# A change to a kernel

A Trainium2 kernel in raw Bass. Each change is traced through the code before it is run; then its result is given, and at the end why.

## The inputs

From the reference program:

~~~python
kernel_name = 'mk_vit_tower_d2_tok_img768_r4_accd10'
~~~

The reference program's inputs, by name, type and shape:

~~~text
x: float32 [4, 3, 224, 224]
L0_tok_conv_w: float32 [192, 3, 4, 4]
L0_tok_conv_b: float32 [192]
L0_tok_k_w: float32 [96, 192]
L0_tok_k_b: float32 [96]
L0_tok_v_w: float32 [96, 192]
L0_tok_v_b: float32 [96]
L0_tok_q_w: float32 [96, 192]
L0_tok_q_b: float32 [96]
L0_tok_proj_w: float32 [192, 96]
L0_tok_proj_b: float32 [192]
L0_attn_Wq: float32 [192, 64]
L0_attn_Wk: float32 [192, 64]
L0_attn_Wv: float32 [192, 192]
L0_attn_Wf: float32 [192, 64]
L0_attn_bf: float32 [64]
L0_attn_Wo: float32 [192, 192]
L0_attn_gamma: float32 [192]
L0_attn_beta: float32 [192]
L0_ffn_w1: float32 [192, 96]
L0_ffn_b1: float32 [96]
L0_ffn_w2: float32 [96, 8]
L0_ffn_b2: float32 [8]
L0_ffn_down_w: float32 [8, 192, 256]
L0_ffn_down_b: float32 [8, 256]
L0_ffn_up_w: float32 [8, 256, 192]
L0_ffn_gamma: float32 [192]
L0_ffn_beta: float32 [192]
L1_attn_w_qkv: float32 [576, 192]
L1_attn_w_proj: float32 [192, 192]
L1_attn_b_proj: float32 [192]
L1_ffn_w_in: float32 [1024, 192]
L1_ffn_g_in: float32 [192]
L1_ffn_w_out: float32 [192, 512]
L1_ffn_g_out: float32 [512]
~~~

## The kernel

This version passes the check below. Parts that the changes do not touch are left out, as marked.

~~~python
from contextlib import ExitStack
import concourse.bass as bass
from concourse import mybir
F32 = mybir.dt.float32
F32R = mybir.dt.float32r
BF16 = mybir.dt.bfloat16
U32 = mybir.dt.uint32
I32 = mybir.dt.int32
ACT = mybir.ActivationFunctionType
ALU = mybir.AluOpType
AX = mybir.AxisListType
B = 4
TOK = 3136
D = 192
KC = 96
T = 112
TPI = TOK // T
NT = B * TPI
CH = 448
TPC = CH // T
CPI = TOK // CH
NC = B * CPI
X1 = 49
# ... lines 24 to 33 stand in the diff
REGION = TOK * B + CH
NTILE = 2 * TOK * B // CH + E - 1
ROWS = E * REGION + (E - 1) * CH
def allocator(nc, ctx, held=None):
    def sb(name, shape, dt=F32):
        return ctx.enter_context(nc.sbuf_tensor(name, shape, dt))
    def ps(name, shape, dt=F32):
        return ctx.enter_context(nc.psum_tensor(name, shape, dt))
    def sem(name):
        s = ctx.enter_context(nc.semaphore(name))
        if held is not None:
            held.append(s)
        return s
    return sb, ps, sem
def mixer_phase(nc, ins, h, bns, eye, held):
    with ExitStack() as ctx:
        sb, ps, sem = allocator(nc, ctx, held)
        conv = sb("conv", [KC, 2, X1])
        wqkv = sb("wqkv", [KC, 3, 2, 96])
        bqkv = sb("bqkv", [1, 3, 96])
        projT = sb("projT", [96, D + 1])
# ... lines 55 to 72 stand in the diff
        rden = sb("rden", [T, TPC, 1])
        pscore = [ps(f"pscore{i}", [128, 2, 512]) for i in range(2)]
        ppre = [ps(f"ppre{i}", [T, 512]) for i in range(2)]
# ... lines 76 to 82 stand in the diff
        folded = sem("folded")
        y_mm = sem("y_mm")
        y_out = sem("y_out")
        pre_mm = sem("pre_mm")
        pre_max = sem("pre_max")
        max_ready = sem("max_ready")
        shift_mm = sem("shift_mm")
        y_shifted = sem("y_shifted")
        scores = sem("scores")
        exped = sem("exped")
        pv = sem("pv")
        o_out = sem("o_out")
        proj_mm = sem("proj_mm")
        proj_out = sem("proj_out")
# ... lines 97 to 102 stand in the diff
            sp.dma_start(conv[:], ins["conv"]).then_inc(w_in, 16)
            sp.dma_start(wqkv[:], ins["wqkv"]).then_inc(w_in, 16)
            sp.dma_start(bqkv[:], ins["bqkv"]).then_inc(w_in, 16)
            sp.dma_start(projT[:], ins["projT"]).then_inc(w_in, 16)
            sp.dma_start(projb[:], ins["projb"]).then_inc(w_in, 16)
# ... lines 108 to 138 stand in the diff
                for j in range(SLOTS):
                    act.wait_ge(scores, g * SLOTS + j + 1)
                    if j >= 3:
                        act.wait_ge(pv, g * SLOTS + j - 2)
                    elif j == 0 and not (isinstance(g, int) and g == 0):
                        act.wait_ge(pv, g * SLOTS)
                    if j < SLOTS - 1:
                        nc.scalar.activation(prob[j % 3][:, :, :], pscore[j % 2][:, :, 0:CH],
                                             ACT.Exp).then_inc(exped, 1)
# ... lines 148 to 155 stand in the diff
                slots(g)
        @block.tensor
        def _(pe):
            pe.wait_ge(w_in, 16 * 7)
            for i in range(3):
                for c in range(2):
                    pe.matmul(pmisc[0:96, i * 64:i * 64 + X1], wqkv[:, i, c, :], conv[:, c, :],
                              start=(c == 0), stop=False)
                pe.matmul(pmisc[0:96, i * 64:i * 64 + X1], bqkv[:, i, :], e48[:, 0:X1],
                          start=False, stop=True).then_inc(fold_mm, 1)
            pe.wait_ge(folded, 5)
            pe.matmul(ppre[0][0:X1, 0:XS], wT[:, 0, 0:X1], wT[:, 1, 0:XS], start=True, stop=True).then_inc(fold_mm, 1)
            pe.matmul(pout[:, 0:D + 1], wT[:, 2, :], projT[:], start=True, stop=False)
# ... lines 169 to 211 stand in the diff
                    pe.wait_ge(o_out, g)
                if j < SLOTS - 1:
                    for i in range(2):
                        mm = pe.matmul(pout[i * LO:(i + 1) * LO, 0:CH], xkey[b % 2][:, 2 * j + i, :],
                                       prob[j % 3][:, i, :], start=(j == 0), stop=(i == 1 and j == SLOTS - 2),
                                       tile_position=(0, i * LO))
                else:
                    mm = pe.matmul(pout[0:LO, 0:CH], xkey[b % 2][:, 2 * j, :], prob[j % 3][:, 0, :],
                                   start=False, stop=True, tile_position=(0, 0))
                mm.then_inc(pv, 1)
            def project(g, r):
                for i in range(2):
                    q = 2 * r + i
# ... lines 225 to 274 stand in the diff
        @block.vector
# ... lines 276 to 282 stand in the diff
            nc.vector.tensor_copy(wT[:, 1:3, 0:X1],
                                  pmisc[0:96, 64:192].rearrange("p (i c) -> p i c", i=2)[:, :, 0:X1]).then_inc(folded, 1)
            nc.vector.tensor_copy(wT[:, 1, LO:XS], pmisc[0:96, 64:64 + X1]).then_inc(folded, 1)
            nc.vector.tensor_copy(wT[:, 2, LO:XS], pmisc[0:96, 128:128 + X1]).then_inc(folded, 1)
            dve.wait_ge(fold_mm, 5)
            nc.vector.tensor_copy(A2[0:X1, :], ppre[0][0:X1, 0:XS]).then_inc(folded, 1)
# ... lines 289 to 312 stand in the diff
                    dve.wait_ge(scores, g * SLOTS)
# ... lines 314 to 322 stand in the diff
                nc.vector.reciprocal(rden[:, 2 * r:2 * r + 2, :], two[:, :, D:D + 1]).then_inc(proj_rden, 1)
                dve.wait_ge(proj_rden, 2 * g + r + 1)
                for i in range(2):
                    nc.vector.tensor_scalar(h[:, g * TPC + 2 * r + i, :], two[:, i, 0:D], rden[:, 2 * r + i, :], None,
                                            ALU.mult).then_inc(proj_out, 1)
# ... lines 328 to 343 stand in the diff
                    take_projected(g - 1, 0)
# ... lines 345 to 358 stand in the diff
            dve.wait_ge(proj_out, 4 * NC)
            take_stats(NC - 1)
def inverse_root(nc, dve, link, out, var, root, t):
    link(nc.vector.reciprocal(root, root))
    link(nc.vector.tensor_tensor(t, root, root, ALU.mult))
    link(nc.vector.tensor_tensor(t, t, var, ALU.mult))
    link(nc.vector.tensor_scalar(t, t, -0.5, 1.5, ALU.mult, ALU.add))
    return nc.vector.tensor_tensor(out, root, t, ALU.mult)
def finish_stats(nc, name, bns, mean, rstd, vtok, eps, held=(), own=None):
    with ExitStack() as ctx:
        sb, ps, sem = allocator(nc, ctx, own)
# ... lines 370 to 372 left out
        done = sem(f"stats_{name}")
        ready = sem(f"var_{name}_ready")
        rooted = sem(f"root_{name}_ready")
        block = ctx.enter_context(nc.Block())
        if held:
            @block.sync
# ... lines 379 to 381 left out
        @block.scalar
# ... lines 383 to 386 left out
        @block.vector
        def _(dve):
            nc.vector.tensor_tensor(mean[:], bns[:, :, 1], bns[:, :, 4], ALU.add).then_inc(done, 1)
            nc.vector.tensor_tensor(dif[:], bns[:, :, 1], bns[:, :, 4], ALU.subtract).then_inc(done, 1)
            nc.vector.tensor_tensor(var[:], bns[:, :, 2], bns[:, :, 5], ALU.add).then_inc(done, 1)
            dve.wait_ge(done, 3)
            nc.vector.tensor_scalar(mean[:], mean[:], 0.5, None, ALU.mult).then_inc(done, 1)
            nc.vector.scalar_tensor_tensor(dif[:], dif[:], D / 4, dif[:], ALU.mult, ALU.mult).then_inc(done, 1)
            dve.wait_ge(done, 5)
            nc.vector.tensor_tensor(var[:], var[:], dif[:], ALU.add).then_inc(done, 1)
            dve.wait_ge(done, 6)
            nc.vector.tensor_scalar(vtok[:], var[:], 1.0 / D, None, ALU.mult).then_inc(done, 1)
            dve.wait_ge(done, 7)
            nc.vector.tensor_scalar(var[:], vtok[:], eps, None, ALU.add).then_inc(ready, 1)
            count = [7]
            def link(ins):
                count[0] = count[0] + 1
                ins.then_inc(done, 1)
                dve.wait_ge(done, count[0])
# ... lines 406 to 408 left out
def retention_phase(nc, ins, h, bns, mean, rstd, eye, held):
    M = 64
    V1 = D + 1
    with ExitStack() as ctx:
        sb, ps, sem = allocator(nc, ctx, held)
# ... lines 414 to 429 left out
        xT = sb("xT2", [KC, 2, CH])
# ... lines 431 to 458 left out
        S = {n: sem(f"{n}_2") for n in names}
        block = ctx.enter_context(nc.Block())
# ... lines 461 to 473 left out
            def chunk(g, first=False):
                if not first:
                    pool.wait_ge(S["rst_out"], g)
                pool.wait_ge(S["agg_out"], g + 1)
                nc.gpsimd.tensor_tensor(veps[:], agg[:, :, 1], eps5[:], ALU.add).then_inc(S["poolc"], 1)
                pool.wait_ge(S["poolc"], g + 1)
                nc.gpsimd.tensor_tensor(rst[:], veps[:], mhalf[:], ALU.pow).then_inc(S["rst_out"], 1)
# ... lines 481 to 484 left out
        def _(pe):
# ... lines 486 to 501 left out
            def project(g):
                pe.wait_ge(S["xT_out"], g + 1)
                for dst, w, done in ((pff, wff, "ff_mm"), (pqk, wqk, "qk_mm")):
                    for c in range(2):
                        mm = pe.matmul(dst[:, 0:CH], w[:, c, :], xT[:, c, :], start=(c == 0), stop=(c == 1))
                    mm.then_inc(S[done], 1)
# ... lines 508 to 525 left out
            def attend(g, reset, first):
# ... lines 527 to 531 left out
                for q in range(TPC):
# ... lines 533 to 535 left out
                    pe.matmul(pst[:, 0:V1], ktok[:, q, :], vt[:, q, :], start=(reset and q == 0), stop=True,
                              skip_group_check=True).then_inc(S["st_mm"], 1)
                    mm = pe.matmul(num, at[:, q, :], vt[:, q, :], start=True, stop=(reset and q == 0),
                                   skip_group_check=True)
                    if not (reset and q == 0):
                        mm = pe.matmul(num, qt[:, q * T:(q + 1) * T], snap[:, q, :], start=False, stop=True,
                                       skip_group_check=True)
# ... lines 543 to 559 left out
            def chunk(g, reset=False, first=False, last=False):
                weights(g)
                if not last:
                    transpose_x(g + 1)
                attend(g, reset, first)
                if not last:
                    project(g + 1)
                transpose_n(g)
                if not last:
                    values(g + 1)
                wo_out(g, last)
# ... lines 571 to 585 left out
        def _(act):
            nc.scalar.preload_act_table_set("natural_log_exp_and_others")
            act.wait_ge(S["w_ready"], 10)
            def take_n(g):
                act.wait_ge(S["ntr_mm"], g + 1)
                nc.scalar.copy(nT[:, :, :], ptr[:, :, 0:CH]).then_inc(S["nT_out"], 1)
# ... lines 592 to 607 left out
            def chunk(g, last=False):
                act.wait_ge(S["ktr_mm"], g + 1)
                nc.scalar.copy(ktok[:, :, 0:M],
                               pff[0:T, 0:TPC * 128].rearrange("p (q m) -> p q m", q=TPC)[:, :, 0:M]).then_inc(
                    S["ktok_out"], 1)
                for q in range(TPC):
                    act.wait_ge(S["st_mm"], g * TPC + q + 1)
                    nc.scalar.copy(snap[:, (q + 1) % TPC, :], pst[:, 0:V1]).then_inc(S["snap_out"], 1)
                if not last:
                    gate_and_values(g + 1)
                else:
                    take_n(g)
# ... lines 620 to 624 left out
        def _(dve):
# ... lines 626 to 646 left out
            def take_x(g):
                dve.wait_ge(S["xtr_mm"], g + 1)
                nc.vector.tensor_copy(xT[:, :, :], ptr[:, :, 0:CH]).then_inc(S["xT_out"], 1)
# ... lines 650 to 680 left out
            def scan(g, reset, sums=None):
                dve.wait_ge(S["gate_out"], 2 * g + 2)
                nc.vector.tensor_tensor_scan(cum[:], ones[:], gate[:], 0.0 if reset else tail[:],
                                             ALU.mult, ALU.subtract).then_inc(S["dvec"], 1)
# ... lines 685 to 713 left out
            def chunk(g, reset_next=False, first=False, last=False, enter=True):
                if not first:
                    dve.wait_ge(S["h_out"], g)
                dve.wait_ge(S["at_mm"], g + 1)
                nc.vector.tensor_tensor(at[:, :, :], pat[:, 0:CH].rearrange("p (q t) -> p q t", q=TPC),
                                        mask[:, :].unsqueeze(1).broadcast_to([T, TPC, T]), ALU.mult).then_inc(S["at_out"], 1)
                if not last:
                    take_x(g + 1)
                if not first:
                    add_bias(g - 1)
                if enter:
                    normalise(g + 2)
                if not first:
                    dve.wait_ge(S["bias_out"], g)
                    nc.vector.tensor_copy(spare[:], eye[0:T, 0:1])
                    take_stats(g - 1)
                sums_out(g)
                if not last:
                    gate_in(g + 1)
                    elu_in(g + 1)
                sums_stats(g)
                if last:
                    sums_aggr(g)
                else:
                    scan(g + 1, reset_next, g)
                    q_and_k(g + 1)
                add_out(g)
# ... lines 741 to 765 left out
        sb, ps, sem = allocator(nc, ctx)
# ... lines 767 to 783 left out
def route_phase(nc, ins, h, mean, rstd, eye, weights, gate, slot, shift, tile_e, tile_r, rows_in):
    down, uph, upl = weights
    G3 = 3
    with ExitStack() as ctx:
        sb, ps, sem = allocator(nc, ctx)
# ... lines 789 to 793 left out
        before = sb("before3", [T, T])
# ... lines 795 to 813 left out
        run = sb("run3", [T, E])
# ... lines 815 to 819 left out
        more = sb("more3", [T, E, TOK * B // CH])
# ... lines 821 to 835 left out
        S = {n: sem(f"{n}_3") for n in names}
        stage_in = [sem(f"stage{i}_in_3") for i in range(2)]
        scattered = [sem(f"scattered{i}_3") for i in range(G3)]
        block = ctx.enter_context(nc.Block())
# ... lines 840 to 886 left out
            def chunk(g, i, n, first=False, last=False, enter=True):
                if not first:
                    pool.wait_ge(S["begun"], g)
                pool.wait_ge(S["idx_out"], g + 1)
                nc.gpsimd.tensor_tensor(spare[:], ones[:, 0:1], ones[:, 0:1], ALU.mult).then_inc(S["begun"], 1)
                for q in range(TPC):
                    for k in range(2):
                        nc.gpsimd.indirect_dma_start(
                            rows_in, bass.IndirectOffsetOnAxis(ap=idx[i][:, 2 * q + k:2 * q + k + 1], axis=0),
                            xn[i][:, q, :], None).then_inc(scattered[i], 16)
# ... lines 897 to 900 left out
        def _(pe):
# ... lines 902 to 923 left out
            def logits(g):
                pe.wait_ge(S["r1_out"], g + 1)
                for q in range(TPC):
                    mm = pe.matmul(plg[:, q * E:(q + 1) * E], r1[:, q * T:(q + 1) * T], w2[:], start=True, stop=True,
                                   skip_group_check=True)
                mm.then_inc(S["lg_mm"], 1)
            def rank(g):
# ... lines 931 to 933 left out
                pe.matmul(out[:, 1:TPC + 1, :], ones[:], sel[:, 0:1, :].broadcast_to([T, TPC, E]), start=True, stop=False,
                          skip_group_check=True)
                pe.matmul(out[:, 1:TPC, :], before[:], sel[:, 1:TPC, :], start=False, stop=False, skip_group_check=True)
                for q in range(1, TPC):
                    mm = pe.matmul(out[:, q + 1:TPC + 1, :], ones[:],
                                   sel[:, q:q + 1, :].broadcast_to([T, TPC - q, E]), start=False, stop=(q == TPC - 1),
                                   skip_group_check=True)
                mm.then_inc(S["rank_mm"], 1)
            def chunk(g, i, n, first=False, last=False, enter=True):
                if not last:
                    front(g + 1)
                    transposes(xn[(i + 1) % 3])
                rank(g)
                if not last:
                    router(g + 1)
                    logits(g + 1)
# ... lines 950 to 972 left out
            def chunk(g, i, n, first=False, last=False, enter=True):
                if not last:
                    take_x(g + 1)
                    take_r1(g + 1)
                    take_ex(g + 1)
                if first:
                    high(1)
                    high(2)
                if last:
                    high(3)
                    high(4)
# ... lines 984 to 990 left out
        def _(dve):
# ... lines 992 to 1052 left out
            def split_low(n):
# ... lines 1054 to 1059 left out
                else:
                    rows = slice(0, 64 if n == 2 else 128)
                    nc.vector.tensor_tensor(lo[rows], src[rows], hi[rows].bitcast(F32),
                                            ALU.subtract).then_inc(S["split"], 1)
            def chunk(g, i, n, first=False, last=False, enter=True):
                link, count = linker(g)
                choose(g, link)
                if not last:
                    take_low(g + 1)
                gates(g, link)
                places(g, i, link)
                if not last:
                    softmax_head(g + 1)
                if enter:
                    normalise(g + 2, (i + 2) % 3, n + (1 if i else 0))
                if first:
                    split_low(1)
                    split_low(2)
# ... lines 1078 to 1114 left out
def tile_phase(nc, ins, eye, weights, slot, place, shift, tile_e, tile_r, rows_in, rows_out):
    down, uph, upl = weights
    with ExitStack() as ctx:
        sb, ps, sem = allocator(nc, ctx)
# ... lines 1119 to 1131 left out
        py = [ps(f"py3_{i}", [T, 2, 512]) for i in range(2)]
        names = ("w_in", "xtr_mm", "xT_out", "xL_out", "down_mm", "z_out", "zl_out", "up_mm", "y_out", "dvec")
        S = {n: sem(f"{n}_3b") for n in names}
        x_in = [sem(f"x_in{i}_3b") for i in range(2)]
        y_store = [sem(f"y_store{i}_3b") for i in range(2)]
        wd_in = [sem(f"wd_in{i}_3b") for i in range(2)]
        block = ctx.enter_context(nc.Block())
# ... lines 1139 to 1146 left out
        def after(t, n):
            return not isinstance(t, int) or t >= n
        @block.sync
        def _(sp):
            sp.dma_start(downb[:], ins["downb"]).then_inc(S["w_in"], 16)
            def rows(ap, t):
# ... lines 1153 to 1178 left out
        def _(pe):
# ... lines 1180 to 1201 left out
            def up(t, i):
# ... lines 1203 to 1206 left out
                for q in range(TPC):
                    cols = slice(q * T, (q + 1) * T)
                    for m in range(2):
                        for n, (zz, w) in enumerate(((zh, uph), (zl, uph), (zh, upl))):
                            mm = pe.matmul(py[i][:, q // 2, (q % 2) * D:(q % 2 + 1) * D], zz[i][m][:, cols],
                                           w[:, bass.ds(2 * e + m, 1), :], start=(m + n == 0), stop=(m + n == 3),
                                           skip_group_check=True)
# ... lines 1214 to 1269 left out
        def _(dve):
# ... lines 1271 to 1275 left out
            def take_y(t, i, n):
                if not isinstance(t, int) or t >= 2:
                    dve.wait_ge(y_store[i], 16 * n)
                for pair in range(2):
                    dve.wait_ge(S["up_mm"], 2 * t + pair + 1)
                    nc.vector.tensor_copy(yb[i][:, 2 * pair:2 * pair + 2, :].rearrange("p q d -> p (q d)"),
                                          py[i][:, pair, 0:2 * D]).then_inc(S["y_out"], 1)
# ... lines 1283 to 1306 left out
def linear_attention_phase(nc, ins, h, bns, mean, rstd, eye, gate, place, rows_out):
# ... lines 1308 to 1310 left out
    with ExitStack() as ctx:
        sb, ps, sem = allocator(nc, ctx)
# ... lines 1313 to 1339 left out
        xh = sb("xh4", [128, 2, CH], F32R)
        xl = sb("xl4", [128, CH], F32R)
# ... lines 1342 to 1361 left out
        S = {n: sem(f"{n}_4") for n in names}
        gathered = [sem(f"gathered{i}_4") for i in range(2)]
        block = ctx.enter_context(nc.Block())
# ... lines 1365 to 1415 left out
        def _(pe):
# ... lines 1417 to 1450 left out
            def map_out(b, c):
                for r in range(2):
                    n = b * PAIRS + 2 * c + r
                    pe.wait_ge(S["h_out"], n + 1)
                    for i in range(2):
# ... lines 1456 to 1458 left out
                        mm = pe.matmul(dst, xTB[:, ts], wimg[0:RB + 1, 1, :], start=False, stop=True,
                                       skip_group_check=True)
# ... lines 1461 to 1667 left out
                    nc.vector.tensor_copy(wh[:, :, dst], wT[:, :, src]).then_inc(S["split"], 1)
# ... lines 1669 to 1706 left out
def bit_ffn_phase(nc, ins, h, bns, mean, rstd, var, eye, out):
    HID = 512
    MAGIC = 12582912.0
    with ExitStack() as ctx:
        sb, ps, sem = allocator(nc, ctx)
# ... lines 1712 to 1728 left out
        xq = sb("xq5", [T, TPC, D], BF16)
        xT = sb("xT5", [KC, 2, CH], BF16)
# ... lines 1731 to 1755 left out
        S = {n: sem(f"{n}_5") for n in names}
        block = ctx.enter_context(nc.Block())
# ... lines 1758 to 1760 left out
        def _(sp):
# ... lines 1762 to 1764 left out
            def store(g):
                sp.wait_ge(S["o_out"], 2 * g + 2)
                sp.dma_start(out_t[:, bass.ds(g * TPC, TPC), :], ho[:]).then_inc(S["stored"], 16)
# ... lines 1768 to 1771 left out
        def _(pool):
# ... lines 1773 to 1777 left out
            def weigh(g, pair):
                for q in (2 * pair, 2 * pair + 1):
                    if g:
                        pool.wait_ge(S["yr_out"], g)
                    pool.wait_ge(S["y_out"], g * TPC + q + 1)
# ... lines 1783 to 1791 left out
        def _(pe):
# ... lines 1793 to 1806 left out
            def into(g, q):
                if g * TPC + q >= 2:
                    pe.wait_ge(S["y_out"], g * TPC + q - 1)
# ... lines 1810 to 1822 left out
            def enter(g):
# ... lines 1824 to 1826 left out
            def outof(g, pair):
                if 2 * g + pair:
                    pe.wait_ge(S["o_out"], 2 * g + pair)
# ... lines 1830 to 1854 left out
        def _(act):
# ... lines 1856 to 1859 left out
            def take_x(g):
                act.wait_ge(S["xtr_mm"], g + 1)
                nc.scalar.copy(xT[:, :, :], pxt[:, :, :]).then_inc(S["xT_out"], 1)
# ... lines 1863 to 1866 left out
            def squares(g, q):
# ... lines 1868 to 1871 left out
                act.wait_ge(S["y_out"], g * TPC + q + 1)
# ... lines 1873 to 1878 left out
            def take_y(g):
                for half in range(2):
                    act.wait_ge(S["ytr_mm"], 2 * g + half + 1)
                    nc.scalar.copy(yT[:, 2 * half:2 * half + 2, :],
                                   pyt[:, half, 0:2 * CH].rearrange("p (k c) -> p k c", k=2)).then_inc(S["yT_out"], 1)
# ... lines 1884 to 1905 left out
        def _(dve):
# ... lines 1907 to 1912 left out
            def largest_in(g):
                dve.wait_ge(S["xg_out"], g + 1)
                nc.vector.tensor_reduce(am[:], xg[:], AX.X, ALU.max, apply_absolute_value=True).then_inc(S["am_out"], 1)
# ... lines 1916 to 1934 left out
            nc.vector.tensor_reduce(wsum[:, 1:2], wout[:], AX.XY, ALU.add, apply_absolute_value=True).then_inc(S["wc"], 1)
# ... lines 1936 to 1952 left out
            def quant_in(g):
# ... lines 1954 to 1965 left out
                nc.vector.tensor_scalar(xq[:], xr[:], MAGIC, None, ALU.subtract).then_inc(S["xq_out"], 1)
            def gated(g, q):
# ... lines 1968 to 1971 left out
                nc.vector.scalar_tensor_tensor(y[:, q, :], pup[q % 2][0:T], dx[g % 2][:, q:q + 1], sg[q % 2][:],
                                               ALU.mult, ALU.mult).then_inc(S["y_out"], 1)
# ... lines 1974 to 1985 left out
            def quant_y(g):
# ... lines 1987 to 1990 left out
                if g:
                    dve.wait_ge(S["o_out"], 2 * g)
# ... lines 1993 to 2001 left out
            def result(g, pair):
# ... lines 2003 to 2010 left out
                st.then_inc(S["o_out"], 1)
# ... lines 2012 to 2037 left out
        sb, ps, sem = allocator(nc, ctx)
# ... lines 2039 to 2052 left out
def kernel(**inputs):
    import numpy as np
    import concourse.bacc as bacc
    from concourse.bass_utils import run_bass_kernel_spmd as run
    f = {k: np.ascontiguousarray(v) for k, v in inputs.items()}
    lay = {}
    x = f["x"].reshape(B, 3, 56, 4, 56, 4).transpose(0, 1, 3, 5, 2, 4).reshape(B, 48, TOK)
    x1 = np.ones((B, X1, TOK), np.float32)
# ... lines 2061 to 2067 stand in the diff
    conv[:, 48] = f["L0_tok_conv_b"]
    lay["conv"] = conv.reshape(2, KC, X1).transpose(1, 0, 2)
    w = np.stack([f["L0_tok_q_w"].T, f["L0_tok_k_w"].T, f["L0_tok_v_w"].T])
    lay["wqkv"] = w.reshape(3, 2, KC, 96).transpose(2, 0, 1, 3)
    lay["bqkv"] = np.stack([f["L0_tok_q_b"], f["L0_tok_k_b"], f["L0_tok_v_b"]])[None]
    projT = np.zeros((96, D + 1), np.float32)
    projT[:, 0:D] = f["L0_tok_proj_w"].T
    lay["projT"] = projT
    projb = np.ones((1, D + 1), np.float32)
    projb[0, 0:D] = f["L0_tok_proj_b"]
    lay["projb"] = projb
    e48 = np.zeros((1, 128), np.float32)
    e48[0, 48] = e48[0, LO + 48] = 1.0
    lay["e48"] = e48
    lay["eye"] = np.eye(128, dtype=np.float32)
    def pieces(w, n=2):
        return w.reshape(n, w.shape[0] // n, -1).transpose(1, 0, 2)
    lay["wqk"] = pieces(np.concatenate([f["L0_attn_Wq"], f["L0_attn_Wk"]], 1))
    lay["wff"] = pieces(np.concatenate([f["L0_attn_Wf"], f["L0_attn_Wf"]], 1))
    lay["bff"] = np.concatenate([f["L0_attn_bf"], f["L0_attn_bf"]])[:, None]
# ... lines 2088 to 2091 left out
    lay["sgn"] = np.repeat(np.float32([1.0, -1.0]), 64)[:, None]
    lay["mask"] = np.triu(np.ones((T, T), np.float32))
    E = 8
    def parts(w):
        return np.stack([w[0:128], np.concatenate([w[128:D], w[128:D]], 0)], 1)
    lay["w1"] = parts(f["L0_ffn_w1"])
    lay["b1"] = f["L0_ffn_b1"][:, None]
    lay["w2"] = np.concatenate([f["L0_ffn_w2"], f["L0_ffn_b2"][None]], 0)
# ... lines 2100 to 2102 left out
    lay["gam3"] = np.broadcast_to(f["L0_ffn_gamma"], (T, D))
# ... lines 2104 to 2118 left out
    arrays, ins = {}, {}
# ... lines 2120 to 2122 left out
        ins[name] = nc.dram_tensor(f"in_{name}", a.shape, mybir.dt.from_np(a.dtype), kind="ExternalInput").ap()
# ... lines 2124 to 2127 left out
~~~

## The check

Each version is built for the chip and then run in the instruction-level simulator with its race detector on. The run must end, and the outputs must be finite and agree with the reference within bounds. A version can fail by a data race, a semaphore race, a deadlock, NaN or inf, wrong values, a read of memory that it has not written, or a refusal by the build. The simulator fills memory that was never written with NaN and refuses most reads of bytes that still belong to an earlier tile.

## Change 1, to the kernel above

~~~diff
--- before.py
+++ after.py
@@ -24,10 +24,17 @@
 LO = 64
 XS = LO + X1
 KT = 25
-KEYS = KT * 128
+KEYS_A = 1600
+KEYS_B = TOK - KEYS_A
+HALF = 1664
+BLOCKS = KEYS_B // 512
+REST = KEYS_A - KEYS_B
+UNITS = 2 * BLOCKS * TPC + 1
 ZMIN = -13.815509557963773
 SHIFT_SLOT = 11
 PROJECT_SLOTS = (2, 4)
+EXTRA_SLOTS = (2, 4, 6)
+Y_SLOT = 7
 SLOTS = 13
 E = 8
 HID = 256
@@ -55,18 +62,21 @@
         projb = sb("projb", [1, D + 1])
         e48 = sb("e48", [1, 128])
         wT = sb("wT", [96, 3, 128])
-        A2 = sb("A2", [XS, XS])
+        A2 = sb("A2", [X1, XS])
         W2 = sb("W2", [128, D + 1])
         eyer = sb("eyer", [T, T], F32R)
-        x32 = [sb(f"x32_{i}", [XS, KEYS]) for i in range(2)]
-        xhl = [sb(f"xhl_{i}", [XS, KEYS], F32R) for i in range(2)]
+        xq = sb("xq", [X1, TOK])
+        x32 = sb("x32", [XS, HALF])
+        xh = [sb(f"xh_{i}", [XS, HALF], F32R) for i in range(2)]
+        xl = [sb(f"xl_{i}", [XS, HALF], F32R) for i in range(2)]
         xkey = [sb(f"xkey_{i}", [128, KT, LO]) for i in range(2)]
+        ynext = sb("ynext", [XS, CH])
         y32 = sb("y32", [XS, CH])
         ysum = sb("ysum", [XS, CH])
         yh1 = sb("yh1", [XS, CH], F32R)
         yh = sb("yh", [XS, CH], F32R)
         yl = sb("yl", [XS, CH], F32R)
-        pmax = sb("pmax", [T, TPC, CPI])
+        pmax = sb("pmax", [T, TPC, 2 * BLOCKS + 1])
         negmax = sb("negmax", [T, TPC, XS], F32R)
         prob = [sb(f"prob{i}", [128, 2, CH]) for i in range(3)]
         oT = sb("oT", [128, CH])
@@ -76,7 +86,11 @@
         pout = ps("pout", [128, 512])
         pmisc = ps("pmisc", [128, 512])
         w_in = sem("w_in")
-        x_in = [sem(f"x_in{i}") for i in range(2)]
+        x_in = sem("x_in")
+        key_in = [sem(f"key_in{i}") for i in range(2)]
+        xq_in = sem("xq_in")
+        y_hi = sem("y_hi")
+        y_kept = sem("y_kept")
         zeroed = sem("zeroed")
         x_split = sem("x_split")
         fold_mm = sem("fold_mm")
@@ -97,6 +111,8 @@
         dvec = sem("dvec")
         proj_rden = sem("proj_rden")
         stat_out = sem("stat_out")
+        units = [(q, half, block) for q in range(TPC) for block in range(BLOCKS) for half in range(2)]
+        units.insert(2 * BLOCKS, (0, 0, BLOCKS))
         block = ctx.enter_context(nc.Block())
         @block.sync
         def _(sp):
@@ -108,31 +124,44 @@
             sp.dma_start(e48[:], ins["e48"]).then_inc(w_in, 16)
             sp.dma_start(eye[:], ins["eye"]).then_inc(w_in, 16)
             for b in range(B):
-                if b < 2:
-                    sp.wait_ge(zeroed, b + 1)
+                if b == 0:
+                    sp.wait_ge(zeroed, 1)
                 else:
+                    sp.wait_ge(x_split, 2 * b)
+                sp.dma_start(x32[0:X1, 0:KEYS_A], ins["xT"][b][:, 0:KEYS_A]).then_inc(x_in, 16)
+                sp.dma_start(x32[LO:XS, 0:KEYS_B], ins["xT"][b][:, KEYS_A:TOK]).then_inc(x_in, 16)
+                if b >= 2:
                     sp.wait_ge(pv, SLOTS * CPI * (b - 1))
-                sp.dma_start(x32[b % 2][0:X1, 0:TOK], ins["xT"][b]).then_inc(x_in[b % 2], 16)
-                sp.dma_start(x32[b % 2][LO:XS, 0:TOK], ins["xT"][b]).then_inc(x_in[b % 2], 16)
-                sp.dma_start(xkey[b % 2][:], ins["xkey"][b]).then_inc(x_in[b % 2], 16)
+                sp.dma_start(xkey[b % 2][:], ins["xkey"][b]).then_inc(key_in[b % 2], 16)
+                if b >= 1:
+                    sp.wait_ge(y_mm, CPI * b)
+                sp.dma_start(xq[:], ins["xT"][b]).then_inc(xq_in, 16)
         @block.gpsimd
         def _(pool):
-            nc.gpsimd.memset(x32[0][:], 0.0).then_inc(zeroed, 1)
-            nc.gpsimd.memset(x32[1][:], 0.0).then_inc(zeroed, 1)
+            nc.gpsimd.memset(x32[:], 0.0).then_inc(zeroed, 1)
             nc.gpsimd.memset(negmax[:].bitcast(F32), 0.0).then_inc(zeroed, 1)
             nc.gpsimd.memset(wT[:], 0.0).then_inc(zeroed, 1)
+            pool.wait_ge(zeroed, 3)
+            nc.gpsimd.memset(A2[:], 0.0).then_inc(zeroed, 1)
             pool.wait_ge(zeroed, 4)
-            nc.gpsimd.memset(A2[:], 0.0).then_inc(zeroed, 1)
-            pool.wait_ge(zeroed, 5)
-            for b in range(1, B):
-                pool.wait_ge(x_in[b % 2], 48 * (b // 2 + 1))
-                pool.wait_ge(x_split, 2 * b)
+            def split(b):
+                pool.wait_ge(x_in, 32 * (b + 1))
                 if b >= 2:
                     pool.wait_ge(pv, SLOTS * CPI * (b - 1))
-                nc.gpsimd.tensor_copy(xhl[b % 2][:], x32[b % 2][:]).then_inc(x_split, 1)
+                nc.gpsimd.tensor_copy(xh[b % 2][:], x32[:]).then_inc(x_split, 1)
                 pool.wait_ge(x_split, 2 * b + 1)
-                nc.gpsimd.tensor_tensor(xhl[b % 2][LO:XS, :], x32[b % 2][LO:XS, :],
-                                        xhl[b % 2][LO:XS, :].bitcast(F32), ALU.subtract).then_inc(x_split, 1)
+                nc.gpsimd.tensor_tensor(xl[b % 2][:], x32[:], xh[b % 2][:].bitcast(F32),
+                                        ALU.subtract).then_inc(x_split, 1)
+            for g in range(NC):
+                pool.wait_ge(y_out, g + 1)
+                if g:
+                    pool.wait_ge(pre_max, g * UNITS)
+                nc.gpsimd.tensor_copy(yh1[:], ynext[:]).then_inc(y_hi, 1)
+                if g:
+                    pool.wait_ge(y_shifted, 2 * g)
+                nc.gpsimd.tensor_copy(y32[:], ynext[:]).then_inc(y_kept, 1)
+                if g % CPI == 3 and g // CPI + 1 < B:
+                    split(g // CPI + 1)
         @block.scalar
         def _(act):
             def slots(g):
@@ -148,8 +177,12 @@
                     else:
                         nc.scalar.activation(prob[j % 3][:, 0, :], pscore[j % 2][:, 0, 0:CH],
                                              ACT.Exp).then_inc(exped, 1)
-            act.wait_ge(x_in[0], 48)
-            nc.scalar.copy(xhl[0][:], x32[0][:]).then_inc(x_split, 1)
+                act.wait_ge(pv, (g + 1) * SLOTS)
+                if not (isinstance(g, int) and g == 0):
+                    act.wait_ge(proj_mm, 2 * g)
+                nc.scalar.copy(oT[:], pout[:, 0:CH]).then_inc(o_out, 1)
+            act.wait_ge(x_in, 32)
+            nc.scalar.copy(xh[0][:], x32[:]).then_inc(x_split, 1)
             nc.scalar.preload_act_table(ACT.Exp)
             slots(0)
             with act.Fori(1, NC) as g:
@@ -169,43 +202,50 @@
             pe.matmul(pout[:, 0:D + 1], e48[:], projb[:], start=False, stop=True).then_inc(fold_mm, 1)
             pe.wait_ge(folded, 8)
             def make_y(g, b, c):
-                pe.matmul(pmisc[0:XS, 0:CH], A2[:], x32[b % 2][:, bass.ds(c * CH, CH)],
+                pe.matmul(pmisc[0:XS, 0:CH], A2[:], xq[:, bass.ds(c * CH, CH)],
                           start=True, stop=True).then_inc(y_mm, 1)
-            def first_scores(g, b, k):
-                q, kc = k // CPI, k % CPI
-                pe.wait_ge(pre_max, g * TPC * CPI + k - 1) if k >= 2 else pe.wait_ge(pre_max, g * TPC * CPI)
-                pe.matmul(ppre[k % 2][:, 0:CH], yh1[:, q * T:(q + 1) * T],
-                          xhl[b % 2][:, kc * CH:(kc + 1) * CH], start=True, stop=True).then_inc(pre_mm, 1)
+            def first_scores(g, b, u):
+                q, half, block = units[u]
+                rows = slice(half * LO, half * LO + X1)
+                before = [v for v in range(u) if units[v][1] == half]
+                pe.wait_ge(pre_max, g * UNITS + (before[-1] + 1 if before else 0))
+                if block < BLOCKS:
+                    pe.matmul(ppre[half][:, :], yh1[rows, q * T:(q + 1) * T],
+                              xh[b % 2][rows, block * 512:(block + 1) * 512], start=True, stop=True,
+                              tile_position=(half * LO, 0)).then_inc(pre_mm, 1)
+                    return
+                for q in range(TPC):
+                    mm = pe.matmul(ppre[half][:, q * REST:(q + 1) * REST], yh1[rows, q * T:(q + 1) * T],
+                                   xh[b % 2][rows, BLOCKS * 512:KEYS_A], start=True, stop=True,
+                                   tile_position=(half * LO, 0), skip_group_check=True)
+                mm.then_inc(pre_mm, 1)
             def shift(g):
                 pe.wait_ge(max_ready, (g + 1) * TPC)
                 for q in range(TPC):
                     mm = pe.matmul(pmisc[0:XS, q * T:(q + 1) * T], negmax[:, q, :], eyer[:],
                                    start=True, stop=True)
                 mm.then_inc(shift_mm, 1)
-            def slot_scores(g, b, j, between=lambda: None):
+            def slot_scores(g, b, j, half, passes=(0, 0, 0), run=lambda half: half):
                 if j >= 2:
                     pe.wait_ge(exped, g * SLOTS + j - 1)
                 elif j == 0:
                     pe.wait_ge(exped, g * SLOTS)
-                if j == 0:
-                    pe.wait_ge(y_shifted, 2 * g + 1)
-                    for i in range(2):
-                        pe.matmul(pscore[0][:, i, 0:CH], xhl[b % 2][:, i * 128:(i + 1) * 128], yh[:],
-                                  start=True, stop=False)
-                    pe.wait_ge(y_shifted, 2 * g + 2)
-                    for i in range(2):
-                        mm = pe.matmul(pscore[0][:, i, 0:CH], xhl[b % 2][:, i * 128:(i + 1) * 128], yl[:],
-                                       start=False, stop=True)
-                    mm.then_inc(scores, 1)
-                    return
-                for i in range(2 if j < SLOTS - 1 else 1):
-                    k = 2 * j + i
-                    out, keys = pscore[j % 2][:, i, 0:CH], xhl[b % 2][:, k * 128:(k + 1) * 128]
-                    pe.matmul(out, keys, yh[:], start=True, stop=False)
-                    mm = pe.matmul(out, keys, yl[:], start=False, stop=True)
-                    if j == SLOTS - 1 or i == 1:
-                        mm.then_inc(scores, 1)
-                    between()
+                keys = slice(j * 128, (j + 1) * 128)
+                for n, (x, y) in enumerate(((xh, yh), (xl, yh), (xh, yl))):
+                    if n != 1 and passes[n // 2]:
+                        half = run(half)
+                    if j == 0 and n == 0:
+                        pe.wait_ge(y_shifted, 2 * g + 1)
+                    if j == 0 and n == 2:
+                        pe.wait_ge(y_shifted, 2 * g + 2)
+                    for i in (1 - half, half) if j < SLOTS - 1 else (0,):
+                        rows = slice(i * LO, i * LO + X1)
+                        mm = pe.matmul(pscore[j % 2][:, i, 0:CH], x[b % 2][rows, keys], y[rows], start=(n == 0),
+                                       stop=(n == 2), tile_position=(i * LO, 0))
+                mm.then_inc(scores, 1)
+                if passes[2]:
+                    half = run(half)
+                return half
             def slot_pv(g, b, j):
                 pe.wait_ge(exped, g * SLOTS + j + 1)
                 if j == 0:
@@ -225,50 +265,63 @@
                     mm = pe.matmul(pmisc[0:T, i * (D + 1):(i + 1) * (D + 1)], oT[:, q * T:(q + 1) * T], W2[:],
                                    start=True, stop=True, skip_group_check=True)
                 mm.then_inc(proj_mm, 1)
-            def chunk(g, b, nxt, first=False, last=False):
-                todo = list(range(TPC * CPI)) if nxt is not None else []
-                def first_pass():
-                    if todo:
-                        first_scores(g + 1, nxt[0], todo.pop(0))
-                slot_scores(g, b, 0)
+            def chunk(g, b, nxt, after, first=False):
+                todo = list(range(UNITS)) if nxt is not None else []
+                def first_pass(half):
+                    if not todo:
+                        return half
+                    u = todo.pop(0)
+                    first_scores(g + 1, nxt[0], u)
+                    return units[u][1]
+                half = slot_scores(g, b, 0, 1)
                 for j in range(SLOTS):
-                    if j == 1 and nxt is not None:
-                        pe.wait_ge(y_out, 2 * (g + 2) - 1)
-                    run = first_pass if 1 <= j < SHIFT_SLOT else lambda: None
-                    if j < SLOTS - 1:
-                        slot_scores(g, b, j + 1, run)
                     if j == 0 and nxt is not None:
-                        if not first:
-                            pe.wait_ge(y_shifted, 2 * g + 2)
+                        pe.wait_ge(y_hi, g + 2)
                         if nxt[0] != b:
                             pe.wait_ge(x_split, 2 * (nxt[0] + 1))
-                        make_y(g + 1, *nxt)
+                            pe.wait_ge(key_in[nxt[0] % 2], 16 * (nxt[0] // 2 + 1))
+                    if j < SLOTS - 1:
+                        passes = (j < SHIFT_SLOT, j < SHIFT_SLOT, j in EXTRA_SLOTS)
+                        half = slot_scores(g, b, j + 1, half, passes, first_pass)
                     if j in PROJECT_SLOTS and not first:
                         if j == PROJECT_SLOTS[0]:
                             pe.wait_ge(o_out, g)
-                            if nxt is not None:
-                                pe.wait_ge(y_out, 2 * (g + 2))
                         else:
                             pe.wait_ge(proj_out, 4 * g - 2)
                         project(g - 1, PROJECT_SLOTS.index(j))
+                    if j == Y_SLOT and after is not None:
+                        if after[0] != b and nxt[0] == b:
+                            pe.wait_ge(xq_in, 16 * (after[0] + 1))
+                        if not first:
+                            pe.wait_ge(proj_out, 4 * g)
+                        make_y(g + 2, *after)
                     if j == SHIFT_SLOT and nxt is not None:
-                        if not first:
+                        if after is not None:
+                            pe.wait_ge(y_out, g + 3)
+                        elif not first:
                             pe.wait_ge(proj_out, 4 * g)
                         shift(g + 1)
                     slot_pv(g, b, j)
-                    run()
             pe.wait_ge(x_split, 2)
+            pe.wait_ge(key_in[0], 16)
+            pe.wait_ge(xq_in, 16)
             make_y(0, 0, 0)
+            pe.wait_ge(y_out, 1)
+            pe.wait_ge(y_hi, 1)
+            make_y(1, 0, 1)
+            for u in range(UNITS):
+                first_scores(0, 0, u)
             pe.wait_ge(y_out, 2)
-            for k in range(TPC * CPI):
-                first_scores(0, 0, k)
             shift(0)
             for b in range(B):
-                chunk(b * CPI, b, (b, 1), first=(b == 0))
-                with pe.Fori(1, CPI - 1) as c:
-                    chunk(b * CPI + c, b, (b, c + 1))
-                chunk(b * CPI + CPI - 1, b, (b + 1, 0) if b + 1 < B else None)
+                chunk(b * CPI, b, (b, 1), (b, 2), first=(b == 0))
+                with pe.Fori(1, CPI - 2) as c:
+                    chunk(b * CPI + c, b, (b, c + 1), (b, c + 2))
+                more = b + 1 < B
+                chunk(b * CPI + CPI - 2, b, (b, CPI - 1), (b + 1, 0) if more else None)
+                chunk(b * CPI + CPI - 1, b, (b + 1, 0) if more else None, (b + 1, 1) if more else None)
             pe.wait_ge(o_out, NC)
+            pe.wait_ge(proj_out, 4 * NC - 4)
             project(NC - 1, 0)
             pe.wait_ge(proj_out, 4 * NC - 2)
             project(NC - 1, 1)
@@ -276,7 +329,7 @@
         def _(dve):
             dve.wait_ge(w_in, 16 * 7)
             nc.vector.tensor_copy(eyer[:], eye[0:T, 0:T]).then_inc(folded, 1)
-            dve.wait_ge(zeroed, 5)
+            dve.wait_ge(zeroed, 4)
             dve.wait_ge(fold_mm, 3)
             nc.vector.tensor_scalar(wT[:, 0, 0:X1], pmisc[0:96, 0:X1], 96 ** -0.5, None,
                                     ALU.mult).then_inc(folded, 1)
@@ -289,24 +342,31 @@
             nc.vector.tensor_copy(W2[:], pout[:, 0:D + 1]).then_inc(folded, 1)
             nc.vector.memset(pmax[:], 0.0).then_inc(folded, 1)
             dve.wait_ge(x_split, 1)
-            nc.vector.tensor_tensor(xhl[0][LO:XS, :], x32[0][LO:XS, :], xhl[0][LO:XS, :].bitcast(F32),
-                                    ALU.subtract).then_inc(x_split, 1)
+            nc.vector.tensor_tensor(xl[0][:], x32[:], xh[0][:].bitcast(F32), ALU.subtract).then_inc(x_split, 1)
             def take_y(g):
                 dve.wait_ge(y_mm, g + 1)
-                nc.vector.tensor_copy(yh1[:], pmisc[0:XS, 0:CH]).then_inc(y_out, 1)
-                nc.vector.tensor_copy(y32[:], pmisc[0:XS, 0:CH]).then_inc(y_out, 1)
-            def take_max(g, k):
-                q, kc = k // CPI, k % CPI
-                dve.wait_ge(pre_mm, g * TPC * CPI + k + 1)
-                nc.vector.reduce_max(pmax[:, q, kc:kc + 1], ppre[k % 2][:, 0:CH], AX.X).then_inc(pre_max, 1)
-                if kc == CPI - 1:
-                    dve.wait_ge(pre_max, g * TPC * CPI + k + 1)
+                if not (isinstance(g, int) and g == 0):
+                    dve.wait_ge(y_kept, g)
+                nc.vector.tensor_copy(ynext[:], pmisc[0:XS, 0:CH]).then_inc(y_out, 1)
+            def take_max(g, u):
+                q, half, block = units[u]
+                dve.wait_ge(pre_mm, g * UNITS + u + 1)
+                if block < BLOCKS:
+                    nc.vector.reduce_max(pmax[:, q, 2 * block + half:2 * block + half + 1], ppre[half][:, :],
+                                         AX.X).then_inc(pre_max, 1)
+                else:
+                    nc.vector.reduce_max(pmax[:, :, 2 * BLOCKS],
+                                         ppre[half][:, 0:TPC * REST].rearrange("p (q k) -> p q k", q=TPC),
+                                         AX.X).then_inc(pre_max, 1)
+                done = [v for v in range(u + 1) if units[v][0] == q and units[v][2] < BLOCKS]
+                if len(done) == 2 * BLOCKS and u >= 2 * BLOCKS:
+                    dve.wait_ge(pre_max, g * UNITS + u + 1)
                     nc.vector.tensor_reduce(negmax[:, q, X1 - 1:XS:LO],
-                                            pmax[:, q:q + 1, :].broadcast_to([T, 2, CPI]),
+                                            pmax[:, q:q + 1, :].broadcast_to([T, 2, 2 * BLOCKS + 1]),
                                             AX.X, ALU.max, negate=True).then_inc(max_ready, 1)
             def shift_y(g, first=False):
                 dve.wait_ge(shift_mm, g + 1)
-                dve.wait_ge(y_out, 2 * (g + 1))
+                dve.wait_ge(y_kept, g + 1)
                 nc.vector.tensor_tensor(ysum[:], y32[:], pmisc[0:XS, 0:CH], ALU.add).then_inc(dvec, 1)
                 dve.wait_ge(dvec, g + 1)
                 if not first:
@@ -314,9 +374,6 @@
                 nc.vector.tensor_copy(yh[:], ysum[:]).then_inc(y_shifted, 1)
                 dve.wait_ge(y_shifted, 2 * g + 1)
                 nc.vector.tensor_tensor(yl[:], ysum[:], yh[:].bitcast(F32), ALU.subtract).then_inc(y_shifted, 1)
-            def take_o(g):
-                dve.wait_ge(pv, (g + 1) * SLOTS)
-                nc.vector.tensor_copy(oT[:], pout[:, 0:CH]).then_inc(o_out, 1)
             def take_projected(g, r):
                 dve.wait_ge(proj_mm, 2 * g + r + 1)
                 two = pmisc[0:T, 0:2 * (D + 1)].rearrange("p (i c) -> p i c", i=2)
@@ -328,16 +385,17 @@
             def take_stats(g):
                 for q in range(TPC):
                     nc.vector.bn_stats(bns[:, g * TPC + q, :], h[:, g * TPC + q, :]).then_inc(stat_out, 1)
-            def chunk(g, first=False, last=False):
+            def chunk(g, first=False, last=False, enter=True):
                 if not last:
-                    take_y(g + 1)
-                    for k in range(TPC * CPI):
-                        if not first and k in (5, 11):
-                            take_projected(g - 1, (5, 11).index(k))
-                        if not first and k == 14:
+                    for u in range(UNITS):
+                        if not first and u in (8, 13):
+                            take_projected(g - 1, (8, 13).index(u))
+                        if not first and u == 16:
                             dve.wait_ge(proj_out, 4 * g)
-                        take_max(g + 1, k)
-                        if not first and k == 14:
+                        if enter and u == 19:
+                            take_y(g + 2)
+                        take_max(g + 1, u)
+                        if not first and u == 16:
                             take_stats(g - 1)
                     shift_y(g + 1)
                 else:
@@ -345,14 +403,15 @@
                     take_projected(g - 1, 1)
                     dve.wait_ge(proj_out, 4 * g)
                     take_stats(g - 1)
-                take_o(g)
             take_y(0)
-            for k in range(TPC * CPI):
-                take_max(0, k)
+            take_y(1)
+            for u in range(UNITS):
+                take_max(0, u)
             shift_y(0, first=True)
             chunk(0, first=True)
-            with dve.Fori(1, NC - 1) as g:
+            with dve.Fori(1, NC - 2) as g:
                 chunk(g)
+            chunk(NC - 2, enter=False)
             chunk(NC - 1, last=True)
             take_projected(NC - 1, 0)
             take_projected(NC - 1, 1)
@@ -2061,7 +2120,9 @@
     x1[:, 0:48] = x
     lay["xT"] = x1
     keys = np.zeros((B, KT * 128, LO), np.float32)
-    keys[:, 0:TOK, 0:X1] = x1.transpose(0, 2, 1)
+    tok = np.concatenate([np.arange(j * 128, j * 128 + 128) + i * KEYS_A for j in range(KT // 2) for i in range(2)]
+                         + [np.arange(KT // 2 * 128, KEYS_A)])
+    keys[:, 0:TOK, 0:X1] = x1.transpose(0, 2, 1)[:, tok]
     lay["xkey"] = keys.reshape(B, KT, 128, LO).transpose(0, 2, 1, 3)
     conv = np.zeros((D, X1), np.float32)
     conv[:, 0:48] = f["L0_tok_conv_w"].reshape(D, 48)
~~~

### Trace

1. Hunks in order.
 - Constants: `KEYS_A` 1600, `KEYS_B` 1536, `HALF` 1664, `BLOCKS` 3, `REST` 64, `UNITS` 25.
 - Buffers: `A2` becomes 49 rows; `xq`, a single `x32`, `xh`/`xl` pairs and `ynext` appear; `pmax` is 7 wide.
 - Semaphores: `x_in` becomes single; `key_in`, `xq_in`, `y_hi`, `y_kept` are added.
 - SP loads key halves, `xkey` and `xq`. Pool copies y to `yh1` and `y32` and splits images 1 to 3. ACT takes over the copy to `oT`.
 - PE: row-tiled `first_scores` into `ppre`, three-pass `slot_scores`, and `make_y` two chunks ahead through `pmisc`.
 - DVE: `take_y` into `ynext`, 25-unit `take_max`, no `take_o`.
 - Host: `xkey` is permuted.

2. Space. Removed: 4 x 12800 = 51200 bytes per partition. Added: 12544 + 6656 + 26624 + 1792 = 47616. `pmax` stays at 28 elements per partition. SBUF shrinks. PSUM: `pscore` 4 banks, `ppre` 2, `pout` 1, `pmisc` 1, total 8, unchanged.

3. Do keys and values agree? Slot j, i=0 uses columns 128j of rows 0:49, tokens 128j onward; i=1 uses rows 64:113, tokens 1600+128j. `tok` lists the same pairs for 12 slots, then 1536..1599, total 24*128+64 = 3136. Slot 12 reads columns 1536..1663 of half 0. Columns 1600..1663 are zeros from `memset(x32[:], 0.0)` and no DMA touches them; exp gives 1, and `xkey` rows there are zero, so numerator and denominator get nothing.

4. Is y present on rows 64:113? `A2` copies `ppre[0][0:X1, 0:XS]`, whose columns 64..112 come from the doubled `wT`; `make_y` with K=49 therefore yields 113 rows, zeros in 49..63. `negmax[:, q, X1 - 1:XS:LO]` fills columns 48 and 112, so both halves are shifted. The passes are xh·yh + xl·yh + xh·yl; the dropped xl·yl is second order. The maximum now uses xh·yh1 only, but the same shift enters numerator and denominator, so a slightly inexact maximum cancels.

5. Units. q0 is u=0..5, the rest unit is u=6, q1 7..12, q2 13..18, q3 19..24. `take_max` reduces at u=6, 12, 18, 24: at u=5 `done` is 6 but `u >= 2 * BLOCKS` fails. Four `max_ready` per chunk, as `shift` waits. The rest unit writes `pmax[:, :, 6]` from [112,4,64]; every `pmax` element is refreshed before its reduction, which waits `pre_max`.

6. PSUM banks. The Trainium skill's PSUM page says writes from different row tiles into one bank collide. `pscore[j % 2][:, i]` is one bank per i, and i is the row tile. `ppre[half]` likewise; the rest unit is half 0. The open groups in `pscore` are interrupted only by writes to other banks, so no `first_mm` clears them. Reuse of `ppre`: u=7 waits 7, u=8 waits 6, u=9 waits 8; each covers the last unit of that half. The rest unit's four starts never accumulate.

7. Is the `scores` increment on only the last mm enough, with order (1-half, half)? The skill's TensorE page states MATMULs complete in program order, so the last covers both tiles.

8. Count of first passes: j=0..10 give 2 each, plus 3 for j in (2,4,6): 25. All are issued before `shift` at j=11.

9. Middle-chunk deadlock trace, g=10. PE at j=0 waits `y_hi` 12. Pool iteration 11 needs `y_out` 12 (taken in DVE chunk 9 at u=19) and `pre_max` 275 (DVE chunk 9 finished), and iteration 10 needed `y_shifted` 20; all earlier. PE has issued u0..6 when project r=0 goes out at j=2; u=7,8 follow at j=3. DVE takes u<8, then the projection, already issued. At j=4 units 9, 10, 11 precede project r=1; u=10 waits for u=8, which DVE takes after projection 0. u=15 at j=6 waits for u=13, behind projection 1, issued at j=4. `make_y(12)` at j=7 waits `proj_out` 40, supplied at u=13. DVE at u=19 needs `y_mm` 13, issued. Nothing circles.

10. `pmisc` overwrites. project r=0 of chunk g follows `y_shifted` 2g+1, which follows the read into `ysum`. r=1 waits 4g-2. `make_y(g+2)` waits 4g. `shift(g+1)` waits `y_out` g+3. In chunk 0, `make_y(2)` follows `slot_scores(0)`, which waited `y_shifted`. In chunk 26 `after` is None and the `elif` waits `proj_out` 104. At the tail, `project(27,0)` waits 108. Each is closed.

11. `ynext`, `yh1`, `y32`. `take_y(g)` waits `y_kept` g, so both Pool copies of g-1 are done (the y32 copy follows the yh1 copy on each core's own partitions). `yh1` is rewritten after `pre_max` g*25, `y32` after `y_shifted` 2g. `shift_y(g)` waits `y_kept` g+1. Prologue: `make_y(1)` waits `y_out` 1; `take_y(1)` waits `y_kept` 1, which Pool iteration 0 gives once `y_out` is 1, without the waits under `if g`.

12. Loads. x32 for b waits `x_split` 2b, so both parts of b-1 are taken; Pool waits 32(b+1), all of both DMAs, and the next pair cannot start before the split. `xh[b%2]` and `xkey[b%2]` for b=2 wait `pv` 91, the end of image 0. `xq` for b waits `y_mm` 7b; for b=1, `make_y(6)` runs in chunk 4 and chunk 5 waits `xq_in` 32. Chunk 6 waits `x_split` 4 and `key_in[1]` 16; Pool does split(1) after iteration 3. Could SP hold up split(2) at iteration 10? SP needs `y_mm` 7 and `x_split` 4, both past. split(3) at 17 needs SP past `pv` 91 and `y_mm` 14, past too.

13. `oT` on ACT. `slots(g)` ends with waits `pv` 13(g+1) and `proj_mm` 2g; PE issues project(g-1) at j=2 and 4 of chunk g, before slot 12's pv. `pout` is rewritten after `pe.wait_ge(o_out, g)`. ACT's later `scores` wait concerns chunk g+1, which PE reaches without `o_out` until its first pv. No cycle; the last value is 28.

14. Counts at the end: DVE takes y 0, 1, then 2..27 over chunks 0..25; PE's last `make_y` is 21+4+2 = 27. They match. `negmax` for g+1 is rewritten only after `shift_mm` of g; `yh` only after all scores of g.

15. Operand legality. K=49 at start partitions 0 and 64 matches `tile_position=(half * LO, 0)`, and both operands are F32R written by rounding copies or subtractions. Output 512 fp32 fits one bank. Pool touches only SBUF, which is why `ynext` exists. The subtractions have both inputs at partition 0.

16. Weighing. No fault was found on a traced path. The riskiest new access is the reuse of `pmisc` by `make_y(g+2)` between a projection and a shift, closed by `pe.wait_ge(proj_out, 4 * g)` and `pe.wait_ge(y_out, g + 3)`. The remaining doubt is the builder's treatment of row-tiled F32R matmuls, on which the Trainium skill states no prohibition. The forecast is a pass.

Verdict before the run: it passes the check (chance of passing: 84 in 100).

### Result

The version passed the check. It also gave the right result on a Trainium2 chip.

## Why change 1 passed

A near version failed with a data race:

~~~text
PsumBankConflict: PSUM bank conflict (core 0): PE WRITE(pmisc) and the earlier DVE READ(pmisc) both use PSUM bank 7, partitions 0-31, and nothing orders them: the earlier instruction is DVE instruction #1199 and engine PE is only synchronized with DVE instructions through #1196.
[cut]
~~~

From that version to this one:

~~~diff
--- before.py
+++ after.py
@@ -322,4 +322,5 @@
                 chunk(b * CPI + CPI - 1, b, (b + 1, 0) if more else None, (b + 1, 1) if more else None)
             pe.wait_ge(o_out, NC)
+            pe.wait_ge(proj_out, 4 * NC - 4)
             project(NC - 1, 0)
             pe.wait_ge(proj_out, 4 * NC - 2)
~~~

The easiest place to break is the tail after the last chunk. `project(NC - 1, 0)` writes `pmisc`, whose last DVE readers are the reciprocal and scalings of `take_projected(26, 1)`. Before the change DVE ran `take_o` after `take_projected`, so `pe.wait_ge(o_out, NC)` also covered those reads. The change moves the `oT` copy to ACT. `o_out` now says that ACT has read `pout`, and Before that copy ACT waits only for `pv` and `proj_mm`, the PE's own counts. It says nothing of DVE's reads in `take_projected(26, 1)`.

The line that keeps the order is `pe.wait_ge(proj_out, 4 * NC - 4)`. With `NC` = 28 it waits for 108, all four scalings of each of the 27 earlier chunks. The near version lacks only this line. Its last `proj_out` wait ahead of `project(27, 0)` was 4·27 − 2 = 106, before `project(26, 1)`. The message fits: PE WRITE(pmisc) meets DVE READ #1199 while PE is synchronized only through #1196. The pair is likely `project(27, 0)` against a read of `take_projected(26, 1)`; the message does not name the source lines.

The rule comes from the message, and the Trainium skill's PSUM page agrees: two engines on one bank and quadrant must be ordered. That page counts this as a hardware error. The near version on a chip: not run.

The trace in hindsight. Step 10 decided it: "At the tail, `project(27,0)` waits 108", and 4·28 − 4 is 108. It does not say why the wait became necessary; step 13 notes `oT` on ACT but does not link this to the lost DVE order. Step 16 names `make_y(g+2)` as the riskiest reuse of `pmisc`, while the near run broke at the tail. The recounted values hold: 25 units, 91, 275, 104, 27, 51200 and 47616 bytes. The result settles step 16's doubt about row-tiled F32R matmuls: the build accepts them, and the chip gave the right result.

To carry over. When a copy moves to another engine, list every wait on its semaphore and check what else the old engine's program order let that wait cover, the code after the loop included.
